# A change to a kernel

A Trainium2 kernel in raw Bass. Each change is traced through the code before it is run; then its result is given, and at the end why.

## The inputs

From the reference program:

~~~python
kernel_name = 'mk_conv_preact_d4_conv_nchw128_9a80d5'
~~~

The reference program's inputs, by name, type and shape:

~~~text
x: float32 [128, 128, 16, 16]
L0_conv_gamma1: float32 [128]
L0_conv_beta1: float32 [128]
L0_conv_gamma2: float32 [128]
L0_conv_beta2: float32 [128]
L0_conv_w1: float32 [128, 128, 3, 3]
L0_conv_w2: float32 [128, 128, 3, 3]
L0_conv_pat1: float32 [3, 3]
L0_conv_pat2: float32 [3, 3]
L1_conv_lk_channel: float32 [64, 64, 1, 1]
L1_conv_lk_spatial: float32 [64, 1, 13, 13]
L1_conv_w1: float32 [16, 64]
L1_conv_b1: float32 [16]
L1_conv_w2: float32 [576, 16]
L1_conv_b2: float32 [576]
L2_conv_Wg: float32 [128, 128]
L2_conv_bg: float32 [128]
L2_conv_Wth: float32 [128, 128]
L2_conv_bth: float32 [128]
L2_conv_Wph: float32 [128, 128]
L2_conv_bph: float32 [128]
L2_conv_Wo: float32 [128, 128]
L2_conv_bo: float32 [128]
L3_conv_g_pos: float32 [3, 128, 128, 3, 3]
L3_conv_g_neg: float32 [3, 128, 128, 3, 3]
L3_conv_bias: float32 [128]
L3_conv_input_factor: float32 []
L3_conv_output_factor: float32 []
~~~

## The kernel

This version passes the check below. Parts that the changes do not touch are left out, as marked.

~~~python
from contextlib import ExitStack
import numpy as np
import concourse.bass as bass
from concourse import mybir
ALU = mybir.AluOpType
ACT = mybir.ActivationFunctionType
F32 = mybir.dt.float32
F16 = mybir.dt.float16
BF16 = mybir.dt.bfloat16
I32 = mybir.dt.int32
I16 = mybir.dt.int16
U8 = mybir.dt.uint8
AX_X = mybir.AxisListType.X
AX_XY = mybir.AxisListType.XY
RMAX = bass.bass_isa.ReduceOp.max
P = 128
NB = 128
HW = 16
PIX = HW * HW
TS_ = 2
NT = NB // TS_
COLS = TS_ * PIX
XCH = 4
XQ = 8
CPG = 4
PD = 64
TAPS = 9
KK = 13
TROWS = HW + HW // 2
TCOLS = TROWS * HW
FROWS = 2 * HW - 1
CCH = 8
NCH = PD // CCH
QA = 15.0
MAGIC = 12582912.0
EPS = 1e-5
DACL = 127.0
VMAX, CUBIC = 0.6, 0.1
C1 = VMAX / DACL * 1024.0
C3 = CUBIC * (VMAX / DACL) ** 3 * 1024.0
FVS = 1024.0
ADCS = 0.01 * 256.0
QMAX = 16.0 * 256.0
NG3 = 3
WPR = 4
GNS = 10
YSTEPS = CCH * TAPS
TAP_ORDER = [4, 0, 1, 2, 3, 5, 6, 7, 8]
def shifted(d):
    lo, hi = max(0, -d), HW - max(0, d)
    return slice(lo, hi), slice(lo + d, hi + d)
def pipeline(eng, n, unroll, peel, lag, step):
    for s in range(peel):
        step(s, s % unroll, s // unroll)
    with eng.Fori(peel // unroll, n // unroll) as i:
        for j in range(unroll):
            step(i * unroll + j, j, i)
    for s in range(n, n + lag):
        step(s, s % unroll, s // unroll)
def used_before(i, j, unroll, lag, ring):
    return i * (unroll // ring) + (j - lag) // ring
def live(t, n):
    return not isinstance(t, int) or 0 <= t < n
def wait(eng, sem, value):
    if not isinstance(value, int) or value > 0:
        eng.wait_ge(sem, value)
def build(nc, d):
    with ExitStack() as ctx:
        def sb(name, shape, dt=F32):
            return ctx.enter_context(nc.sbuf_tensor(name, shape, dt))
        def sem(name):
            return ctx.enter_context(nc.semaphore(name))
        x1_dram = nc.dram_tensor("x1_scratch", (P, NB, PIX), F32, kind="Internal").ap()
        xm_dram = nc.dram_tensor("xm_scratch", (NB, PD, PIX), F32, kind="Internal").ap()
        y_dram = nc.dram_tensor("y_scratch", (NB, PD, PIX), F32, kind="Internal").ap()
# ... lines 76 to 79 left out
        X = sb("X", [P, NB, PIX])
        ident = sb("ident", [P, P])
# ... lines 82 to 129 left out
        used = [0]
        def carve(n):
            used[0] += n
            assert used[0] <= NB * PIX
            return xflat[:, used[0] - n:used[0]]
        GW, UW = NG3 * TAPS * P, NG3 * 3 * WPR * P
        uhi = carve(UW // 2).bitcast(F16).rearrange("p (t m o) -> p t m o", m=WPR, o=P)
        ulo = carve(UW // 2).bitcast(F16).rearrange("p (t m o) -> p t m o", m=WPR, o=P)
        kern = carve(PD * TAPS)
        xmt = carve(2 * CCH * PIX).rearrange("p (r c q) -> p r c q", r=2, c=CCH)
        yt = carve(2 * CCH * PIX).rearrange("p (r c q) -> p r c q", r=2, c=CCH)
        shared = used[0]
        band = carve(2 * CCH * TCOLS).rearrange("p (r c q) -> p r c q", r=2, c=CCH)
        xt = carve(2 * 2 * NB).rearrange("p (r h b) -> p r h b", r=2, h=2)
        gpos = carve(GW)
        uw = carve(UW)
        gneg = uw[:, 0:GW]
        used[0] = shared
        th, ph, vv, tg, tu, xb, q1, dac, k2 = (carve(COLS) for _ in range(9))
        yy = carve(2 * COLS).rearrange("p (r q) -> p r q", r=2)
        g2 = carve(2 * COLS).rearrange("p (r b q) -> p r b q", r=2, b=TS_)
        ex = carve(2 * COLS).rearrange("p (b h m) -> p b h m", b=TS_, h=2)
        pt = carve(2 * COLS).rearrange("p (b h n) -> p b h n", b=TS_, h=2)
        mm = carve(4 * COLS).rearrange("p (r m b y x) -> p r m b y x", r=2, m=WPR, b=TS_, x=HW)
        ss = carve(2 * COLS).rearrange("p (r m b y x) -> p r m b y x", r=2, m=2, b=TS_, x=HW)
        ri = carve(NG3 * COLS // 2).bitcast(I16).rearrange("p (g q) -> p g q", g=NG3)
        ki = carve(COLS // 2).bitcast(I16)
# ... lines 157 to 164 left out
        bank = ctx.enter_context(nc.psum_tensor("bank", [P, 8, COLS], F32))
        def img(ap):
            return ap.rearrange("p b (y x) -> p b y x", y=HW)
        s = {n: sem(n) for n in [
            "s_wld", "s_gld", "s_const0", "s_const", "s_tanh", "s_wchain", "s_wmax", "s_wmaxall", "s_wready", "s_gmax", "s_gmaxall",
            "s_gready", "s_flag", "s_wv", "s_wvc", "s_small", "s_mld",
            "s_xst", "s_tab", "s_gmean", "s_gvar", "s_rstd", "s_bn1v", "s_bn1r", "s_coef1",
            "s_u1", "s_h1", "s_conv1", "s_keep1", "s_bn1s", "s_bn2v", "s_bn2r", "s_coef2",
            "s_u2", "s_h2", "s_conv2", "s_xr", "s_xa", "s_x1", "s_st", "s_stc", "s_grp", "s_grc", "s_pow", "s_coef", "s_cfc",
            "s_pooled", "s_g1", "s_mix", "s_mixev", "s_xp",
            "s_hid", "s_gelu", "s_one", "s_kps", "s_kern",
            "s_gsub", "s_gscale", "s_gexp", "s_xt", "s_xtc", "s_toe", "s_y", "s_ybank",
            "s_x2", "s_gn2", "s_grp2", "s_pow2", "s_g2", "s_proj", "s_thph", "s_v", "s_f", "s_mx", "s_ex", "s_rc", "s_pn",
            "s_tr", "s_pt", "s_wy", "s_tg", "s_u", "s_x3", "s_gn3", "s_grp3", "s_pow3", "s_rb3", "s_dac", "s_ki", "s_k2",
            "s_fv", "s_vf", "s_vhi", "s_vlo", "s_conv3", "s_mm", "s_ss", "s_yy", "s_clamp", "s_r12", "s_sum", "s_xb", "s_o", "s_fac",
        ]}
        held = {e.engine: sem(f"s_held_{n}") for n, e in (("act", nc.scalar), ("dve", nc.vector), ("pool", nc.gpsimd), ("pe", nc.tensor))}
        def settled(eng):
            eng.sem_inc(held[eng.engine], 1)
        xld = [sem(f"s_xld{k}") for k in range(XQ)]
        xin_ld = [sem(f"s_xin{k}") for k in range(4)]
        x1_st = [sem(f"s_x1st{k}") for k in range(4)]
        xm_st = [sem(f"s_xmst{k}") for k in range(2)]
        xmt_ld = [sem(f"s_xmt{k}") for k in range(2)]
        band_ld = [sem(f"s_band{k}") for k in range(2)]
        y_st = [sem(f"s_yst{k}") for k in range(2)]
        fx_ld = [sem(f"s_fx{k}") for k in range(4)]
        fy_ld = [sem(f"s_fy{k}") for k in range(2)]
        o_st = [sem(f"s_ost{k}") for k in range(2)]
        block = ctx.enter_context(nc.Block())
        @block.sync
        def _(sp):
            sp.dma_start(pats[:, 0, :], d["pat1"].to_broadcast([P, TAPS])).then_inc(s["s_wld"], 16)
            sp.dma_start(pats[:, 1, :], d["pat2"].to_broadcast([P, TAPS])).then_inc(s["s_wld"], 16)
            for n in range(4):
                sp.dma_start(bnp[:, n:n + 1], d["bn"][n]).then_inc(s["s_wld"], 16)
            sp.dma_start(wbuf[:, 0:TAPS, :], d["w1"]).then_inc(s["s_wld"], 16)
            sp.dma_start(wbuf[:, TAPS:2 * TAPS, :], d["w2"]).then_inc(s["s_wld"], 16)
            with sp.Fori(0, NB // XCH // XQ) as i:
                for k in range(XQ):
                    c = i * (XQ * XCH) + k * XCH
                    sp.wait_ge(s["s_xst"], i * (XQ * XCH) + 1)
                    sp.dma_start(X[:, bass.ds(c, XCH), :], x_cb[:, bass.ds(c, XCH), :]).then_inc(xld[k], 16)
            for ap, src in [(mixw, "mixw"), (w1t, "lw1t"), (b1c, "lb1"), (w2t[0:16, :], "lw2t"), (w2t[16:17, :], "lb2"),
                            (wgs, "wg"), (wot, "wot"), (wtht, "wtht"), (wpht, "wpht")]:
                sp.dma_start(ap[:, :], d[src]).then_inc(s["s_mld"], 16)
            for n, v in enumerate(["bg", "bth", "bph", "bo", "bias3"]):
                sp.dma_start(vecs[:, n:n + 1], d[v]).then_inc(s["s_mld"], 16)
            sp.dma_start(vecs[:, 5:6], d["inf"].to_broadcast([P, 1])).then_inc(s["s_mld"], 16)
            sp.dma_start(vecs[:, 6:7], d["outf"].to_broadcast([P, 1])).then_inc(s["s_mld"], 16)
            sp.wait_ge(s["s_flag"], 1)
            def step(t, j, i):
                if live(t, NT):
                    wait(sp, s["s_x1"], t - 3)
                    sp.dma_start(xin[:, j % 4], x_cb[:, bass.ds(t * TS_, TS_), :]).then_inc(xin_ld[j % 4], 16)
                q = t - 5
                if live(q, NT):
                    sp.wait_ge(s["s_xp"], 2 * q + 2)
                    sp.dma_start(x1_dram[:, bass.ds(q * TS_, TS_), :], x1[:, (j - 5) % 4]).then_inc(x1_st[(j - 5) % 4], 16)
                    sp.wait_ge(s["s_mixev"], q + 1)
                    sp.dma_start(xm_ob[:, bass.ds(q * TS_, TS_), :], xms[:, (j - 5) % 2]).then_inc(xm_st[(j - 5) % 2], 16)
            pipeline(sp, NT, 4, 8, 5, step)
        @block.gpsimd
        def _(pool):
            pool.memset(ident[:], 0.0)
            pool.memset(group[:], 1.0 / CPG)
            pool.memset(neghalf[:], -0.5).then_inc(s["s_const0"], 1)
            pool.wait_ge(s["s_const0"], 1)
            pool.affine_select(out=ident[:], in_=ident[:], compare_op=ALU.not_equal, fill=1.0, base=0,
                               pattern=[[-1, P]], channel_multiplier=1).then_inc(s["s_const0"], 1)
            gv = group[:].rearrange("c (g r) -> c g r", r=CPG)
            pool.affine_select(out=gv, in_=gv, compare_op=ALU.is_ge, fill=0.0, base=0,
                               pattern=[[-CPG, P // CPG], [0, CPG]], channel_multiplier=1).then_inc(s["s_const0"], 1)
            pool.wait_ge(s["s_const0"], 3)
            pool.affine_select(out=gv, in_=gv, compare_op=ALU.is_ge, fill=0.0, base=CPG - 1,
                               pattern=[[CPG, P // CPG], [0, CPG]], channel_multiplier=-1).then_inc(s["s_const"], 1)
            for n in range(2):
                pool.wait_ge(s["s_wmax"], n + 1)
                pool.partition_all_reduce(wred[:, 2 + n:3 + n], wred[:, n:n + 1], P, RMAX).then_inc(s["s_wmaxall"], 1)
            pool.wait_ge(s["s_wmax"], 3)
            pool.partition_all_reduce(wred[:, 9:10], wred[:, 8:9], P, RMAX).then_inc(s["s_wmaxall"], 1)
            pool.wait_ge(s["s_gvar"], 1)
            pool.tensor_tensor(tab[:, 6, :], tab[:, 5, :], neghalf[:], ALU.pow).then_inc(s["s_rstd"], 1)
            pool.wait_ge(s["s_bn1v"], 1)
            pool.tensor_tensor(col[:, 2:3], col[:, 1:2], neghalf[:, 0:1], ALU.pow).then_inc(s["s_bn1r"], 1)
            pool.wait_ge(s["s_bn2v"], 1)
            pool.tensor_tensor(col[:, 6:7], col[:, 5:6], neghalf[:, 0:1], ALU.pow).then_inc(s["s_bn2r"], 1)
            def step(t, j, i):
                q = t - 2
                if live(q, NT):
                    k = (j - 2) % 4
                    pool.wait_ge(s["s_grc"], 3 * q + 3)
                    wait(pool, s["s_xp"], 2 * (q - 1))
                    pool.tensor_tensor(ra[:, k, :], ve[:, k, :], neghalf[:, 0:TS_], ALU.pow).then_inc(s["s_pow"], 1)
                q = t - 3
                if live(q, NT):
                    k = (j - 3) % 4
                    pool.wait_ge(s["s_coef"], q + 1)
                    if live(t - 2, NT):
                        pool.wait_ge(s["s_pow"], q + 2)
                    for b in range(TS_):
                        wait(pool, s["s_xp"], 2 * q + b)
                        settled(pool)
                        pool.tensor_scalar(x1[PD:P, k, b, :], x1[PD:P, k, b, :], ram[PD:P, k, b:b + 1], rb[PD:P, k, b:b + 1],
                                           ALU.mult, ALU.add).then_inc(s["s_xp"], 1)
            pipeline(pool, NT, 4, 8, 3, step)
        @block.scalar
        def _(act):
            act.wait_ge(s["s_wld"], 8 * 16)
            for n in range(2):
                w = wbuf[:, n * TAPS:(n + 1) * TAPS, :]
                nc.scalar.activation(w, w, ACT.Tanh).then_inc(s["s_tanh"], 1)
            def step(t, j, i):
                if live(t, NT):
                    if isinstance(t, int) and t == 0:
                        act.wait_ge(s["s_coef1"], 1)
                    wait(act, s["s_h1"], t - 1)
                    settled(act)
                    for b in range(TS_):
                        nc.scalar.activation(hu8[:, j % 2, b, :], X[:, bass.ds(t * TS_ + b, 1), :].rearrange("p a b -> p (a b)"),
                                             ACT.Relu, bias=b1[:, bass.ds(t * TS_ + b, 1)],
                                             scale=a1[:, bass.ds(t * TS_ + b, 1)]).then_inc(s["s_u1"], 1)
                q = t - 1
                if live(q, NT):
                    act.wait_ge(s["s_conv1"], q + 1)
                    settled(act)
                    nc.scalar.activation(X[:, bass.ds(q * TS_, TS_), :], bank[:, (j - 1) % 2, :].rearrange("p (b q) -> p b q", b=TS_),
                                         ACT.Copy).then_inc(s["s_keep1"], 1)
            pipeline(act, NT, 4, 8, 1, step)
            act.wait_ge(s["s_coef2"], 1)
            act.wait_ge(s["s_h1"], NT)
            act.wait_ge(s["s_keep1"], NT)
            def step(t, j, i):
                if live(t, NT):
                    wait(act, s["s_h2"], t - 1)
                    settled(act)
                    nc.scalar.activation(hu8[:, j % 2], X[:, bass.ds(t * TS_, TS_), :], ACT.Relu,
                                         bias=col[:, 8:9], scale=col[:, 7:8]).then_inc(s["s_u2"], 1)
                    act.wait_ge(xin_ld[j % 4], 16 * used_before(i, j, 4, 0, 4) + 16)
                    settled(act)
                    nc.scalar.activation(xin[:, j % 4, 1, :], xin[:, j % 4, 1, :], ACT.Identity,
                                         bias=b0[:, bass.ds(t * TS_ + 1, 1)], scale=a0p[:, bass.ds(t * TS_ + 1, 1)]).then_inc(s["s_xa"], 1)
                q = t - 3
                if live(q, NT):
                    k = (j - 3) % 4
                    act.wait_ge(s["s_coef"], q + 1)
                    wait(act, s["s_mix"], q - 1)
                    for b in range(TS_):
                        nc.scalar.activation(g1[:, (j - 3) % 2, b, :], x1[0:PD, k, b, :], ACT.Identity,
                                             bias=rb[0:PD, k, b:b + 1], scale=ra[0:PD, k, b:b + 1]).then_inc(s["s_g1"], 1)
                q = t - 4
                if live(q, NT):
                    act.wait_ge(s["s_mix"], q + 1)
                    wait(act, xm_st[j % 2], 16 * used_before(i, j, 4, 4, 2))
                    nc.scalar.activation(xms[:, j % 2].rearrange("p a b -> p (a b)"), bank[0:PD, 4 + j % 2, :],
                                         ACT.Copy).then_inc(s["s_mixev"], 1)
            pipeline(act, NT, 4, 8, 4, step)
            act.wait_ge(s["s_hid"], 1)
            act.wait_ge(s["s_one"], 1)
            nc.scalar.activation(hid[0:16, :], bank[0:16, 6, 0:NB], ACT.Gelu, bias=b1c[:, 0:1]).then_inc(s["s_gelu"], 1)
            act.wait_ge(s["s_kps"], 1)
            act.wait_ge(s["s_u2"], NT)
            for h in range(2):
                nc.scalar.activation(kern[:, h * 288:(h + 1) * 288], bank[:, h, 0:288], ACT.Copy).then_inc(s["s_kern"], 1)
        def conv(pe, out, h, n, exact, done):
            o, r = img(out), img(h)
            for i, tap in enumerate(TAP_ORDER):
# ... lines 332 to 334 left out
                if i == 0:
                    with pe.If(exact > 0):
                        for part in (wmid, wlo):
                            for tap in TAP_ORDER:
                                (yo, yi), (xo, xi) = shifted(tap // 3 - 1), shifted(tap % 3 - 1)
                                nc.tensor.matmul(o[:, :, yo, xo], part[:, n, tap, :], r[:, :, yi, xi], start=False,
                                                 stop=False, skip_group_check=True)
            ins.then_inc(done, 1)
        @block.tensor
        def _(pe):
            pe.wait_ge(s["s_const"], 1)
            pe.wait_ge(s["s_tab"], 3)
            nc.tensor.matmul(bank[:, 7, 0:NB], group[:], tab[:, 0, :], start=True, stop=True).then_inc(s["s_gmean"], 1)
            pe.wait_ge(s["s_tab"], 5)
            nc.tensor.matmul(bank[:, 7, NB:2 * NB], group[:], tab[:, 4, :], start=True, stop=True).then_inc(s["s_gmean"], 1)
            pe.wait_ge(s["s_flag"], 1)
            residual = pe.value_load(flag[0:1, 0:1])
            def step(t, j, i):
                if live(t, NT):
                    pe.wait_ge(s["s_h1"], t + 1)
                    wait(pe, s["s_keep1"], t - 1)
                    conv(pe, bank[:, j % 2, :].rearrange("p (b q) -> p b q", b=TS_), hbf[:, j % 2], 0, residual, s["s_conv1"])
            pipeline(pe, NT, 4, 8, 0, step)
            pe.wait_ge(s["s_keep1"], NT)
            pe.wait_ge(s["s_mld"], 16 * 16)
            def step(t, j, i):
                if live(t, NT):
                    pe.wait_ge(s["s_h2"], t + 1)
                    wait(pe, s["s_x1"], t - 1)
                    conv(pe, bank[:, j % 2, :].rearrange("p (b q) -> p b q", b=TS_), hbf[:, j % 2], 1, residual, s["s_conv2"])
                q = t - 3
                if live(q, NT):
                    pe.wait_ge(s["s_g1"], 2 * q + 2)
                    wait(pe, s["s_mixev"], q - 1)
                    settled(pe)
                    nc.tensor.matmul(bank[0:PD, 4 + (j - 3) % 2, :].rearrange("p (a b) -> p a b", a=TS_), mixw[:], g1[:, (j - 3) % 2],
                                     start=True, stop=True).then_inc(s["s_mix"], 1)
                q = t - 1
                if live(q, NT):
                    pe.wait_ge(s["s_st"], q + 1)
                    wait(pe, s["s_grc"], 3 * (q - 1) + 1)
                    nc.tensor.matmul(bank[:, 7, 0:2 * TS_], group[:], mv[:, (j - 1) % 4].rearrange("p a b -> p (a b)"),
                                     start=True, stop=True).then_inc(s["s_grp"], 1)
            pipeline(pe, NT, 4, 8, 3, step)
            pe.wait_ge(s["s_pooled"], NT)
            nc.tensor.matmul(bank[0:16, 6, 0:NB], w1t[:], pooled[0:PD, :], start=True, stop=True).then_inc(s["s_hid"], 1)
            pe.wait_ge(s["s_gelu"], 1)
            for h in range(2):
                ins = nc.tensor.matmul(bank[:, h, 0:288], hid[:], w2t[:, h * 288:(h + 1) * 288], start=True, stop=True)
            ins.then_inc(s["s_kps"], 1)
            nc.tensor.matmul(bank[:, 2, 0:P], wgs[:], wot[:], start=True, stop=True)
            nc.tensor.matmul(bank[:, 3, 0:1], wot[:], vecs[:, 0:1], start=True, stop=True).then_inc(s["s_wv"], 1)
        @block.vector
        def _(dve):
            V = nc.vector
            chain = [0]
            def link(ins):
                chain[0] += 1
                ins.then_inc(s["s_wchain"], 1)
                dve.wait_ge(s["s_wchain"], chain[0])
# ... lines 395 to 419 left out
            with dve.Fori(0, NB // XCH // XQ) as i:
                for k in range(XQ):
                    dve.wait_ge(xld[k], i * 16 + 16)
                    for b in range(XCH):
                        n = i * (XQ * XCH) + k * XCH + b
                        V.bn_stats(st1[:, bass.ds(n, 1), :].rearrange("p a b -> p (a b)"),
                                   X[:, bass.ds(n, 1), :].rearrange("p a b -> p (a b)")).then_inc(s["s_xst"], 1)
            dve.wait_ge(s["s_xst"], NB + 1)
            link(V.memset(col[:], 0.0))
            me, mo, ce, co = st1[:, :, 1], st1[:, :, 4], st1[:, :, 2], st1[:, :, 5]
            T = [tab[:, n, :] for n in range(8)]
# ... lines 431 to 463 left out
            def step(t, j, i):
                if live(t, NT):
                    dve.wait_ge(s["s_u1"], 2 * t + 2)
                    wait(dve, s["s_conv1"], t - 1)
                    V.tensor_scalar(hbf[:, j % 2], hu8[:, j % 2], QA, None, ALU.min).then_inc(s["s_h1"], 1)
                q = t - 1
                if live(q, NT):
                    dve.wait_ge(s["s_keep1"], q + 1)
                    V.bn_stats(st2[:, bass.ds(q, 1), :].rearrange("p a b -> p (a b)"),
                               X[:, bass.ds(q * TS_, TS_), :].rearrange("p a b -> p (a b)")).then_inc(s["s_bn1s"], 1)
            pipeline(dve, NT, 4, 8, 1, step)
            dve.wait_ge(s["s_bn1s"], NT)
# ... lines 476 to 482 left out
            def step(t, j, i):
                q, r, c = t - 1, t - 2, t - 3
                k1, k2, k3 = (j - 1) % 4, (j - 2) % 4, (j - 3) % 4
                if live(t, NT):
                    dve.wait_ge(s["s_u2"], t + 1)
                    wait(dve, s["s_conv2"], t - 1)
                    V.tensor_scalar(hbf[:, j % 2], hu8[:, j % 2], QA, None, ALU.min).then_inc(s["s_h2"], 1)
                if live(c, NT):
                    dve.wait_ge(s["s_pow"], c + 1)
                    V.scalar_tensor_tensor(rb[:, k3, :], gm[:, k3, :, 0], -1.0, ra[:, k3, :], ALU.mult, ALU.mult).then_inc(s["s_cfc"], 1)
                    V.tensor_tensor(sq[:, k3, :], mv[:, k3, :, 0], ra[:, k3, :], ALU.mult).then_inc(s["s_cfc"], 1)
                    V.tensor_scalar(ram[:, k3, :], ra[:, k3, :], 1.0, None, ALU.add).then_inc(s["s_coef"], 1)
                if live(q, NT):
                    dve.wait_ge(s["s_xr"], q + 1)
                    dve.wait_ge(s["s_xa"], q + 1)
                    dve.wait_ge(s["s_conv2"], q + 1)
                    wait(dve, x1_st[k1], 16 * used_before(i, j, 4, 1, 4))
                    wait(dve, s["s_g1"], 2 * (q - 3))
                    V.scalar_tensor_tensor(x1[:, k1].rearrange("p a b -> p (a b)"), bank[:, (j - 1) % 2, :], 1.0 / QA ** 2,
                                           xin[:, k1].rearrange("p a b -> p (a b)"), ALU.mult, ALU.add).then_inc(s["s_x1"], 1)
                if live(c, NT):
                    dve.wait_ge(s["s_cfc"], 2 * c + 2)
                    V.tensor_tensor(pooled[:, bass.ds(c * TS_, TS_)], sq[:, k3, :], rb[:, k3, :], ALU.add).then_inc(s["s_pooled"], 1)
                if live(r, NT):
                    dve.wait_ge(s["s_grp"], r + 1)
                    V.tensor_copy(gm[:, k2].rearrange("p a b -> p (a b)"), bank[:, 7, 0:2 * TS_]).then_inc(s["s_grc"], 1)
                if live(q, NT):
                    dve.wait_ge(s["s_x1"], q + 1)
                    for b in range(TS_):
                        V.bn_stats(bst[:, k1, b, :], x1[:, k1, b, :]).then_inc(s["s_stc"], 1)
                if live(r, NT):
                    dve.wait_ge(s["s_grc"], 3 * r + 1)
                    V.tensor_tensor(sq[:, k2, :], gm[:, k2, :, 0], gm[:, k2, :, 0], ALU.mult).then_inc(s["s_grc"], 1)
                if live(q, NT):
                    dve.wait_ge(s["s_stc"], 5 * q + 1)
                    settled(dve)
                    V.bn_aggr(mv[:, k1, 0, :], bst[:, k1, 0, :]).then_inc(s["s_stc"], 1)
                    dve.wait_ge(s["s_stc"], 5 * q + 2)
                    settled(dve)
                    V.bn_aggr(mv[:, k1, 1, :], bst[:, k1, 1, :]).then_inc(s["s_stc"], 1)
                if live(r, NT):
                    dve.wait_ge(s["s_grc"], 3 * r + 2)
                    V.scalar_tensor_tensor(ve[:, k2, :], gm[:, k2, :, 1], EPS, sq[:, k2, :], ALU.add, ALU.subtract).then_inc(s["s_grc"], 1)
                if live(t, NT):
                    dve.wait_ge(xin_ld[j % 4], 16 * used_before(i, j, 4, 0, 4) + 16)
                    V.tensor_scalar(xin[:, j % 4, 0, :], xin[:, j % 4, 0, :], a0p[:, bass.ds(t * TS_, 1)],
                                    b0[:, bass.ds(t * TS_, 1)], ALU.mult, ALU.add).then_inc(s["s_xr"], 1)
                if live(q, NT):
                    dve.wait_ge(s["s_stc"], 5 * q + 4)
                    V.tensor_tensor(sq[:, k1, :], mv[:, k1, :, 0], mv[:, k1, :, 0], ALU.mult).then_inc(s["s_stc"], 1)
                    dve.wait_ge(s["s_stc"], 5 * q + 5)
                    V.tensor_tensor(mv[:, k1, :, 1], mv[:, k1, :, 1], sq[:, k1, :], ALU.add).then_inc(s["s_st"], 1)
            pipeline(dve, NT, 4, 8, 3, step)
            dve.wait_ge(s["s_wv"], 1)
            V.tensor_copy(wvt[:], bank[:, 2, 0:P])
            link(V.tensor_tensor(hb5[:], bank[:, 3, 0:1], vecs[:, 3:4], ALU.add))
            V.tensor_scalar(hb5[:], hb5[:], 0.5, None, ALU.mult).then_inc(s["s_wvc"], 1)
        @block.sync
        def _(sp):
            for k in range(2):
                sp.wait_ge(xm_st[k], 16 * NT // 2)
            sp.wait_ge(s["s_u2"], NT)
            sp.dma_start(gpos, d["gpos"].rearrange("p a b -> p (a b)")).then_inc(s["s_gld"], 16)
            sp.dma_start(gneg, d["gneg"]).then_inc(s["s_gld"], 16)
            def step(t, j, i):
                if live(t, NCH):
                    k = j % 2
                    wait(sp, s["s_y"], YSTEPS * (t - 1))
                    sp.dma_start(xmt[:, k], xm_dram[:, bass.ds(t * CCH, CCH), :]).then_inc(xmt_ld[k], 16)
                    for yi in range(HW // 2):
                        lo = (HW // 2 - 1 - yi) * HW
                        sp.dma_start(band[yi * HW:(yi + 1) * HW, k], d["band"][:, bass.ds(t * CCH, CCH), lo:lo + TCOLS]) \
                            .then_inc(band_ld[k], 16)
                q = t - 1
                if live(q, NCH):
                    sp.wait_ge(s["s_y"], YSTEPS * (q + 1))
                    sp.dma_start(y_dram[:, bass.ds(q * CCH, CCH), :], yt[:, (j - 1) % 2]).then_inc(y_st[(j - 1) % 2], 16)
            pipeline(sp, NCH, 2, 2, 1, step)
        @block.tensor
        def _(pe):
            def step(t, j, i):
                if live(t, PD):
                    k, c = j // CCH, j % CCH
                    if c == 0:
                        pe.wait_ge(xmt_ld[k], 16 * used_before(i, k, 2, 0, 2) + 16)
                    wait(pe, s["s_xtc"], t - 1)
                    for h in range(2):
                        ins = nc.tensor.transpose(bank[:, 4 + j % 2, h * NB:(h + 1) * NB], xmt[:, k, c, h * P:(h + 1) * P], ident[:])
                    ins.then_inc(s["s_xt"], 1)
                q = t - 1
                if live(q, PD):
                    jq = (j - 1) % (2 * CCH)
                    k, c = jq // CCH, jq % CCH
                    if c == 0:
                        pe.wait_ge(band_ld[k], 16 * (HW // 2) * (used_before(i, j, 2 * CCH, 1, 2 * CCH) + 1))
                    pe.wait_ge(s["s_xtc"], q + 1)
                    wait(pe, s["s_ybank"], q - 1)
                    for h in range(2):
                        ins = nc.tensor.matmul(bank[:, jq % 2, 0:PIX], xt[:, jq % 2, h, :],
                                               band[:, k, c, (1 - h) * P:(1 - h) * P + PIX], start=(h == 0), stop=(h == 1))
                    ins.then_inc(s["s_toe"], 1)
            pe.wait_ge(s["s_kern"], 2)
            pe.wait_ge(s["s_wvc"], 1)
            pipeline(pe, PD, 2 * CCH, 2 * CCH, 1, step)
        @block.scalar
        def _(act):
            def step(t, j, i):
                if live(t, PD):
                    act.wait_ge(s["s_xt"], t + 1)
                    wait(act, s["s_toe"], t - 1)
                    nc.scalar.activation(xt[:, j % 2].rearrange("p h b -> p (h b)"), bank[:, 4 + j % 2, 0:2 * NB],
                                         ACT.Copy).then_inc(s["s_xtc"], 1)
            pipeline(act, PD, 4, 4, 0, step)
        @block.gpsimd
        def _(pool):
            pool.wait_ge(s["s_gld"], 2 * 16)
            pool.tensor_tensor(gpos, gpos, gneg, ALU.subtract).then_inc(s["s_gsub"], 1)
            pool.wait_ge(s["s_gmax"], 1)
            pool.partition_all_reduce(wred[:, 11:12], wred[:, 10:11], P, RMAX).then_inc(s["s_gmaxall"], 1)
            pool.wait_ge(s["s_gscale"], 1)
            pool.tensor_scalar(gpos, gpos, wred[:, 13:14], FVS, ALU.mult, ALU.mult).then_inc(s["s_gsub"], 1)
            g = gpos.rearrange("p (t x o) -> p t x o", x=3, o=P)
            u = uw.rearrange("p (t m o) -> p t m o", m=WPR, o=P)
            pool.wait_ge(s["s_gsub"], 2)
            pool.tensor_copy(u[:, :, 0, :], g[:, :, 0, :])
            pool.tensor_copy(u[:, :, 3, :], g[:, :, 2, :])
            pool.tensor_tensor(u[:, :, 1, :], g[:, :, 0, :], g[:, :, 2, :], ALU.add).then_inc(s["s_gsub"], 1)
            pool.wait_ge(s["s_gsub"], 3)
            pool.tensor_tensor(u[:, :, 2, :], u[:, :, 1, :], g[:, :, 1, :], ALU.subtract).then_inc(s["s_gsub"], 1)
            pool.wait_ge(s["s_gsub"], 4)
            pool.tensor_tensor(u[:, :, 1, :], u[:, :, 1, :], g[:, :, 1, :], ALU.add).then_inc(s["s_gsub"], 1)
            pool.wait_ge(s["s_gsub"], 5)
            pool.tensor_scalar(u[:, :, 1:3, :], u[:, :, 1:3, :], 0.5, 1.0, ALU.mult, ALU.mult).then_inc(s["s_gsub"], 1)
            pool.wait_ge(s["s_gsub"], 6)
            pool.tensor_copy(uhi, u).then_inc(s["s_gsub"], 1)
            pool.wait_ge(s["s_gsub"], 7)
            pool.tensor_tensor(ulo, u, uhi, ALU.subtract).then_inc(s["s_gready"], 1)
        @block.vector
        def _(dve):
            V = nc.vector
            def step(t, j, i):
                if live(t, PD // 2):
                    if isinstance(t, int) and t == 1:
                        dve.wait_ge(s["s_gsub"], 1)
                        V.tensor_reduce(wred[:, 10:11], gpos, AX_X, ALU.max, apply_absolute_value=True).then_inc(s["s_gmax"], 1)
                    if isinstance(t, int) and t == 2:
                        dve.wait_ge(s["s_gmaxall"], 1)
                        V.tensor_scalar(wred[:, 11:12], wred[:, 11:12], 1e-30, 1e30, ALU.max, ALU.min).then_inc(s["s_gexp"], 1)
                        dve.wait_ge(s["s_gexp"], 1)
                        V.tensor_scalar(wred[:, 12:13].bitcast(I32), wred[:, 11:12].bitcast(I32), 0x7F800000, None,
                                        ALU.bitwise_and).then_inc(s["s_gexp"], 1)
                        dve.wait_ge(s["s_gexp"], 2)
                        V.tensor_scalar(wred[:, 14:15], wred[:, 12:13], ADCS / FVS / FVS, None, ALU.mult)
                        V.reciprocal(wred[:, 13:14], wred[:, 12:13]).then_inc(s["s_gscale"], 1)
                    k, c = j * 2 // CCH, j * 2 % CCH
                    if c == 0:
                        dve.wait_ge(xmt_ld[k], 16 * used_before(i, k, 2, 0, 2) + 16)
                        wait(dve, y_st[k], 16 * used_before(i, k, 2, 0, 2))
                    for n, tap in enumerate(TAP_ORDER):
                        (yo, yi), (xo, xi) = shifted(tap // 3 - 1), shifted(tap % 3 - 1)
                        for e in range(2):
                            src = xmt[:, k, c + e, :].rearrange("p (y x) -> p y x", y=HW)[:, yi, xi]
                            dst = yt[:, k, c + e, :].rearrange("p (y x) -> p y x", y=HW)[:, yo, xo]
                            if n == 0:
                                dve.wait_ge(s["s_toe"], 2 * t + e + 1)
                                add = bank[:, e, 0:PIX].rearrange("p (y x) -> p y x", y=HW)
                            else:
                                dve.wait_ge(s["s_y"], 2 * TAPS * t + 2 * n + e - 1)
                                add = dst
                            ins = V.scalar_tensor_tensor(dst, src, kern[:, bass.ds(t * (2 * TAPS) + e * TAPS + tap, 1)], add,
                                                         ALU.mult, ALU.add)
                            ins.then_inc(s["s_y"], 1)
                        if n == 0:
                            dve.wait_ge(s["s_y"], 2 * TAPS * t + 2)
                            dve.sem_inc(s["s_ybank"], 2)
            dve.wait_ge(s["s_kern"], 2)
            pipeline(dve, PD // 2, CCH, CCH, 0, step)
        fx, fy, x3, fo = xin, g1, x1, xp
        @block.sync
        def _(sp):
            for k in range(2):
                sp.wait_ge(y_st[k], 16 * NCH // 2)
            for k in range(4):
                sp.wait_ge(x1_st[k], 16 * NT // 4)
            sp.wait_ge(s["s_xp"], TS_ * NT)
            sp.wait_ge(s["s_mix"], NT)
            def step(t, j, i):
                if live(t, NT):
                    wait(sp, s["s_x3"], t - 3)
                    sp.dma_start(fx[:, j % 4], x1_dram[:, bass.ds(t * TS_, TS_), :]).then_inc(fx_ld[j % 4], 16)
                    wait(sp, s["s_x2"], t - 1)
                    sp.dma_start(fy[:, j % 2], y_cb[:, bass.ds(t * TS_, TS_), :]).then_inc(fy_ld[j % 2], 16)
                q = t - 5
                if live(q, NT):
                    sp.wait_ge(s["s_o"], q + 1)
                    sp.dma_start(out_cb[:, bass.ds(q * TS_, TS_), :], fo[:, (j - 5) % 2]).then_inc(o_st[(j - 5) % 2], 16)
            pipeline(sp, NT, 4, 8, 5, step)
            for k in range(2):
                sp.wait_ge(o_st[k], 16 * NT // 2)
        def turn(j, lag, g):
            return (NG3 * ((j - lag) % 4) + g) % 2
        @block.gpsimd
        def _(pool):
            def step(t, j, i):
                q, u, w = t - 1, t - 2, t - 3
                def inner(c, lag, g):
                    if live(c, NT):
                        r, n = turn(j, lag, g), NG3 * c + g
                        pool.wait_ge(s["s_mm"], n + 1)
                        wait(pool, s["s_yy"], 2 * (n - 1))
                        pool.tensor_tensor(ss[:, r, 0], mm[:, r, 1], mm[:, r, 2], ALU.add).then_inc(s["s_ss"], 1)
                        pool.tensor_tensor(ss[:, r, 1], mm[:, r, 1], mm[:, r, 2], ALU.subtract).then_inc(s["s_ss"], 1)
                if live(t, NT):
                    pool.wait_ge(fx_ld[j % 4], 16 * used_before(i, j, 4, 0, 4) + 16)
                    pool.wait_ge(fy_ld[j % 2], 16 * used_before(i, j, 4, 0, 2) + 16)
                    pool.tensor_tensor(fx[0:PD, j % 4], fx[0:PD, j % 4], fy[:, j % 2], ALU.add).then_inc(s["s_x2"], 1)
                inner(w, 3, 1)
                if live(t, NT):
                    pool.wait_ge(s["s_gn2"], GNS * t + 9)
                    pool.tensor_tensor(ra[:, j % 2, :], ve[:, j % 2, :], neghalf[:, 0:TS_], ALU.pow).then_inc(s["s_pow2"], 1)
                inner(w, 3, 2)
                inner(u, 2, 0)
                if live(q, NT):
                    k = 2 + (j - 1) % 2
                    pool.wait_ge(s["s_gn3"], GNS * q + 9)
                    pool.tensor_tensor(ra[:, k, :], ve[:, k, :], neghalf[:, 0:TS_], ALU.pow).then_inc(s["s_pow3"], 1)
            pipeline(pool, NT, 4, 8, 3, step)
        @block.scalar
        def _(act):
            def step(t, j, i):
                q, u, w = t - 1, t - 2, t - 3
                def currents(c, lag, g):
                    if live(c, NT):
                        r, n = turn(j, lag, g), NG3 * c + g
                        act.wait_ge(s["s_conv3"], n + 1)
                        wait(act, s["s_yy"], 2 * (n - 1))
                        nc.scalar.activation(mm[:, r].rearrange("p m b y x -> p (m b y x)"),
                                             bank[:, 2 * r:2 * r + 2, :].rearrange("p k q -> p (k q)"), ACT.Copy,
                                             scale=wred[:, 14:15]).then_inc(s["s_mm"], 1)
                if live(q, NT):
                    act.wait_ge(s["s_proj"], 3 * q + 1)
# ... lines 724 to 727 left out
                if live(u, NT):
                    act.wait_ge(s["s_ki"], u + 1)
                    nc.scalar.activation(k2, ki, ACT.Square, scale=C3 ** 0.5).then_inc(s["s_k2"], 1)
                currents(w, 3, 1)
                if live(q, NT):
                    act.wait_ge(s["s_proj"], 3 * q + 3)
                    wait(act, s["s_wy"], q)
                    nc.scalar.activation(vv, bank[:, 6, :], ACT.Copy).then_inc(s["s_v"], 1)
                if live(u, NT):
                    act.wait_ge(s["s_vf"], 4 * u + 4)
                    wait(act, s["s_conv3"], NG3 * (u - 1))
                    nc.scalar.activation(vhi[:, (j - 2) % 2].rearrange("p m b y x -> p (m b y x)"),
                                         vf.rearrange("p m b y x -> p (m b y x)"), ACT.Copy).then_inc(s["s_vhi"], 1)
                if live(q, NT):
                    for b in range(TS_):
# ... lines 743 to 749 left out
                if live(q, NT):
                    for b in range(TS_):
                        act.wait_ge(s["s_tr"], 2 * q + b + 1)
                        wait(act, s["s_wy"], q)
                        nc.scalar.activation(pt[:, b].rearrange("p h n -> p (h n)"), bank[:, 5 + b, :], ACT.Copy).then_inc(s["s_pt"], 1)
                if live(t, NT):
                    k = j % 2
                    act.wait_ge(s["s_gn2"], GNS * t + 10)
                    wait(act, s["s_u"], t - 1)
                    for b in range(TS_):
                        nc.scalar.activation(g2[:, k, b, :], fx[:, j % 4, b, :], ACT.Identity, bias=rb[:, k, b:b + 1],
                                             scale=ra[:, k, b:b + 1]).then_inc(s["s_g2"], 1)
                if live(q, NT):
                    act.wait_ge(s["s_wy"], q + 1)
                    wait(act, s["s_u"], q)
                    nc.scalar.activation(tg, bank[:, 7, :], ACT.Tanh, bias=hb5[:, 0:1], scale=0.5).then_inc(s["s_tg"], 1)
                currents(u, 2, 0)
                if live(u, NT):
# ... lines 768 to 770 left out
                if live(q, NT):
                    act.wait_ge(s["s_rb3"], q + 1)
                    wait(act, s["s_ki"], q)
                    for b in range(TS_):
                        nc.scalar.activation(dac[:, b * PIX:(b + 1) * PIX], x3[:, (j - 1) % 4, b, :], ACT.Identity,
                                             bias=rb3[:, b:b + 1], scale=ra3[:, b:b + 1]).then_inc(s["s_dac"], 1)
            act.wait_ge(s["s_gready"], 1)
            act.wait_ge(s["s_toe"], PD)
            pipeline(act, NT, 4, 8, 3, step)
        @block.tensor
# ... lines 781 to 865 left out
        def _(dve):
            V = nc.vector
            def group_stats(x, k, c, t):
                for b in range(TS_):
                    V.bn_stats(bst[:, k, b, :], x[:, b, :]).then_inc(c, 1)
                for b in range(TS_):
                    dve.wait_ge(c, GNS * t + b + 1)
                    settled(dve)
                    V.bn_aggr(mv[:, k, b, :], bst[:, k, b, :]).then_inc(c, 1)
                dve.wait_ge(c, GNS * t + 4)
                V.tensor_tensor(sq[:, k, :], mv[:, k, :, 0], mv[:, k, :, 0], ALU.mult).then_inc(c, 1)
                dve.wait_ge(c, GNS * t + 5)
                V.tensor_tensor(mv[:, k, :, 1], mv[:, k, :, 1], sq[:, k, :], ALU.add).then_inc(c, 1)
            def group_var(src, k, c, t):
                V.tensor_copy(gm[:, k].rearrange("p a b -> p (a b)"), src).then_inc(c, 1)
                dve.wait_ge(c, GNS * t + 7)
                V.tensor_tensor(sq[:, k, :], gm[:, k, :, 0], gm[:, k, :, 0], ALU.mult).then_inc(c, 1)
                dve.wait_ge(c, GNS * t + 8)
                V.scalar_tensor_tensor(ve[:, k, :], gm[:, k, :, 1], EPS, sq[:, k, :], ALU.add, ALU.subtract).then_inc(c, 1)
# ... lines 885 to 887 left out
                def adc(c, lag, g):
                    if live(c, NT):
                        r, n = turn(j, lag, g), NG3 * c + g
                        y = yy[:, r].rearrange("p (b y e x) -> p e b y x", b=TS_, e=2, x=HW)
                        dve.wait_ge(s["s_ss"], 2 * n + 2)
                        wait(dve, s["s_clamp"], n - 1)
                        V.tensor_tensor(y[:, 0], mm[:, r, 0], ss[:, r, 0], ALU.add).then_inc(s["s_yy"], 1)
                        V.tensor_tensor(y[:, 1], ss[:, r, 1], mm[:, r, 3], ALU.subtract).then_inc(s["s_yy"], 1)
                        dve.wait_ge(s["s_yy"], 2 * n + 2)
                        V.tensor_scalar(ri[:, g, :], yy[:, r], QMAX, -QMAX, ALU.min, ALU.max).then_inc(s["s_clamp"], 1)
# ... lines 898 to 978 left out
def kernel(**inputs):
# ... lines 980 to 988 left out
    lo = HW - 1 - KK // 2
    frame[:, lo:lo + KK, lo:lo + KK] = a["L1_conv_lk_spatial"][:, 0, ::-1, ::-1]
    band = _np.stack([frame[:, :, HW - 1 - xi:2 * HW - 1 - xi] for xi in range(HW)], 0)
# ... lines 992 to 1007 left out
    for name, v in laid.items():
        arrays[f"in_{name}"] = _np.ascontiguousarray(v)
        d[name] = nc.dram_tensor(f"in_{name}", v.shape, _mybir.dt.from_np(v.dtype), kind="ExternalInput").ap()
    d["bn"] = [d[f"bn{n}"] for n in range(4)]
    d["out"] = nc.dram_tensor("out", (NB, P, PIX), F32, kind="ExternalOutput").ap()
# ... lines 1013 to 1016 left out
~~~

## The check

Each version is built for the chip and then run in the instruction-level simulator with its race detector on. The run must end, and the outputs must be finite and agree with the reference within bounds. A version can fail by a data race, a semaphore race, a deadlock, NaN or inf, wrong values, a read of memory that it has not written, or a refusal by the build. The simulator fills memory that was never written with NaN and refuses most reads of bytes that still belong to an earlier tile.

## Change 1, to the kernel above

~~~diff
--- before.py
+++ after.py
@@ -44,7 +44,10 @@
 NG3 = 3
 WPR = 4
 GNS = 10
-YSTEPS = CCH * TAPS
+DVE_TAPS = [4, 0, 2, 5, 6, 8]
+PE_TAPS = [1, 3, 7]
+DTAPS, ETAPS = len(DVE_TAPS), len(PE_TAPS)
+YSTEPS = CCH * DTAPS
 TAP_ORDER = [4, 0, 1, 2, 3, 5, 6, 7, 8]
 def shifted(d):
     lo, hi = max(0, -d), HW - max(0, d)
@@ -141,9 +144,12 @@
         shared = used[0]
         band = carve(2 * CCH * TCOLS).rearrange("p (r c q) -> p r c q", r=2, c=CCH)
         xt = carve(2 * 2 * NB).rearrange("p (r h b) -> p r h b", r=2, h=2)
+        band_free = -(-used[0] // COLS)
         gpos = carve(GW)
         uw = carve(UW)
+        gpos_free = -(-used[0] // COLS)
         gneg = uw[:, 0:GW]
+        diag = carve(2 * ETAPS * P).rearrange("p (r e b) -> p r e b", r=2, e=ETAPS)
         used[0] = shared
         th, ph, vv, tg, tu, xb, q1, dac, k2 = (carve(COLS) for _ in range(9))
         yy = carve(2 * COLS).rearrange("p (r q) -> p r q", r=2)
@@ -173,7 +179,7 @@
             "s_u2", "s_h2", "s_conv2", "s_xr", "s_xa", "s_x1", "s_st", "s_stc", "s_grp", "s_grc", "s_pow", "s_coef", "s_cfc",
             "s_pooled", "s_g1", "s_mix", "s_mixev", "s_xp",
             "s_hid", "s_gelu", "s_one", "s_kps", "s_kern",
-            "s_gsub", "s_gscale", "s_gexp", "s_xt", "s_xtc", "s_toe", "s_y", "s_ybank",
+            "s_gsub", "s_gscale", "s_gexp", "s_xt", "s_xtc", "s_diag", "s_toe", "s_y", "s_ybank",
             "s_x2", "s_gn2", "s_grp2", "s_pow2", "s_g2", "s_proj", "s_thph", "s_v", "s_f", "s_mx", "s_ex", "s_rc", "s_pn",
             "s_tr", "s_pt", "s_wy", "s_tg", "s_u", "s_x3", "s_gn3", "s_grp3", "s_pow3", "s_rb3", "s_dac", "s_ki", "s_k2",
             "s_fv", "s_vf", "s_vhi", "s_vlo", "s_conv3", "s_mm", "s_ss", "s_yy", "s_clamp", "s_r12", "s_sum", "s_xb", "s_o", "s_fac",
@@ -192,6 +198,11 @@
         fy_ld = [sem(f"s_fy{k}") for k in range(2)]
         o_st = [sem(f"s_ost{k}") for k in range(2)]
         block = ctx.enter_context(nc.Block())
+        def load_band(sp, t, k):
+            for yi in range(HW // 2):
+                lo = (HW // 2 - 1 - yi) * HW
+                sp.dma_start(band[yi * HW:(yi + 1) * HW, k], d["band"][:, bass.ds(t * CCH, CCH), lo:lo + TCOLS]) \
+                    .then_inc(band_ld[k], 16)
         @block.sync
         def _(sp):
             sp.dma_start(pats[:, 0, :], d["pat1"].to_broadcast([P, TAPS])).then_inc(s["s_wld"], 16)
@@ -214,6 +225,13 @@
             sp.dma_start(vecs[:, 6:7], d["outf"].to_broadcast([P, 1])).then_inc(s["s_mld"], 16)
             sp.wait_ge(s["s_flag"], 1)
             def step(t, j, i):
+                if isinstance(t, int) and t == NT:
+                    for k in range(2):
+                        sp.wait_ge(s["s_u2"], band_free)
+                        load_band(sp, k, k)
+                    sp.wait_ge(s["s_u2"], gpos_free)
+                    sp.dma_start(gpos, d["gpos"].rearrange("p a b -> p (a b)")).then_inc(s["s_gld"], 16)
+                    sp.dma_start(gneg, d["gneg"]).then_inc(s["s_gld"], 16)
                 if live(t, NT):
                     wait(sp, s["s_x1"], t - 3)
                     sp.dma_start(xin[:, j % 4], x_cb[:, bass.ds(t * TS_, TS_), :]).then_inc(xin_ld[j % 4], 16)
@@ -541,18 +559,13 @@
         def _(sp):
             for k in range(2):
                 sp.wait_ge(xm_st[k], 16 * NT // 2)
-            sp.wait_ge(s["s_u2"], NT)
-            sp.dma_start(gpos, d["gpos"].rearrange("p a b -> p (a b)")).then_inc(s["s_gld"], 16)
-            sp.dma_start(gneg, d["gneg"]).then_inc(s["s_gld"], 16)
             def step(t, j, i):
                 if live(t, NCH):
                     k = j % 2
                     wait(sp, s["s_y"], YSTEPS * (t - 1))
                     sp.dma_start(xmt[:, k], xm_dram[:, bass.ds(t * CCH, CCH), :]).then_inc(xmt_ld[k], 16)
-                    for yi in range(HW // 2):
-                        lo = (HW // 2 - 1 - yi) * HW
-                        sp.dma_start(band[yi * HW:(yi + 1) * HW, k], d["band"][:, bass.ds(t * CCH, CCH), lo:lo + TCOLS]) \
-                            .then_inc(band_ld[k], 16)
+                    if not (isinstance(t, int) and t < 2):
+                        load_band(sp, t, k)
                 q = t - 1
                 if live(q, NCH):
                     sp.wait_ge(s["s_y"], YSTEPS * (q + 1))
@@ -578,8 +591,16 @@
                     pe.wait_ge(s["s_xtc"], q + 1)
                     wait(pe, s["s_ybank"], q - 1)
                     for h in range(2):
-                        ins = nc.tensor.matmul(bank[:, jq % 2, 0:PIX], xt[:, jq % 2, h, :],
-                                               band[:, k, c, (1 - h) * P:(1 - h) * P + PIX], start=(h == 0), stop=(h == 1))
+                        nc.tensor.matmul(bank[:, jq % 2, 0:PIX], xt[:, jq % 2, h, :],
+                                         band[:, k, c, (1 - h) * P:(1 - h) * P + PIX], start=(h == 0), stop=False,
+                                         skip_group_check=True)
+                    pe.wait_ge(s["s_diag"], ETAPS * (q + 1))
+                    x = xmt[:, k, c, :].rearrange("p (y x) -> p y x", y=HW)
+                    o = bank[:, jq % 2, 0:PIX].rearrange("p (y x) -> p y x", y=HW)
+                    for e, tap in enumerate(PE_TAPS):
+                        (yo, yi), (xo, xi) = shifted(tap // 3 - 1), shifted(tap % 3 - 1)
+                        ins = nc.tensor.matmul(o[:, yo, xo], diag[:, jq % 2, e, :], x[:, yi, xi], start=False,
+                                               stop=(e == ETAPS - 1), skip_group_check=True)
                     ins.then_inc(s["s_toe"], 1)
             pe.wait_ge(s["s_kern"], 2)
             pe.wait_ge(s["s_wvc"], 1)
@@ -592,10 +613,15 @@
                     wait(act, s["s_toe"], t - 1)
                     nc.scalar.activation(xt[:, j % 2].rearrange("p h b -> p (h b)"), bank[:, 4 + j % 2, 0:2 * NB],
                                          ACT.Copy).then_inc(s["s_xtc"], 1)
+                    for e, tap in enumerate(PE_TAPS):
+                        nc.scalar.activation(diag[:, j % 2, e, :], ident[:], ACT.Copy,
+                                             scale=kern[:, bass.ds(t * TAPS + tap, 1)]).then_inc(s["s_diag"], 1)
+            act.wait_ge(s["s_kern"], 2)
             pipeline(act, PD, 4, 4, 0, step)
         @block.gpsimd
         def _(pool):
             pool.wait_ge(s["s_gld"], 2 * 16)
+            pool.wait_ge(s["s_xp"], TS_ * NT)
             pool.tensor_tensor(gpos, gpos, gneg, ALU.subtract).then_inc(s["s_gsub"], 1)
             pool.wait_ge(s["s_gmax"], 1)
             pool.partition_all_reduce(wred[:, 11:12], wred[:, 10:11], P, RMAX).then_inc(s["s_gmaxall"], 1)
@@ -638,7 +664,7 @@
                     if c == 0:
                         dve.wait_ge(xmt_ld[k], 16 * used_before(i, k, 2, 0, 2) + 16)
                         wait(dve, y_st[k], 16 * used_before(i, k, 2, 0, 2))
-                    for n, tap in enumerate(TAP_ORDER):
+                    for n, tap in enumerate(DVE_TAPS):
                         (yo, yi), (xo, xi) = shifted(tap // 3 - 1), shifted(tap % 3 - 1)
                         for e in range(2):
                             src = xmt[:, k, c + e, :].rearrange("p (y x) -> p y x", y=HW)[:, yi, xi]
@@ -647,13 +673,13 @@
                                 dve.wait_ge(s["s_toe"], 2 * t + e + 1)
                                 add = bank[:, e, 0:PIX].rearrange("p (y x) -> p y x", y=HW)
                             else:
-                                dve.wait_ge(s["s_y"], 2 * TAPS * t + 2 * n + e - 1)
+                                dve.wait_ge(s["s_y"], 2 * DTAPS * t + 2 * n + e - 1)
                                 add = dst
                             ins = V.scalar_tensor_tensor(dst, src, kern[:, bass.ds(t * (2 * TAPS) + e * TAPS + tap, 1)], add,
                                                          ALU.mult, ALU.add)
                             ins.then_inc(s["s_y"], 1)
                         if n == 0:
-                            dve.wait_ge(s["s_y"], 2 * TAPS * t + 2)
+                            dve.wait_ge(s["s_y"], 2 * DTAPS * t + 2)
                             dve.sem_inc(s["s_ybank"], 2)
             dve.wait_ge(s["s_kern"], 2)
             pipeline(dve, PD // 2, CCH, CCH, 0, step)
~~~

### Trace

1. The diff, in order.
 - Constants: `DVE_TAPS` (6), `PE_TAPS` (3), and `YSTEPS` goes from 72 to 48.
 - Carves: adds `band_free`, `gpos_free` and the new buffer `diag`.
 - Semaphores: adds `s_diag`.
 - `load_band` becomes a helper. The first sync block preloads band chunks 0 and 1, `gpos` and `gneg` at `t == NT`. The second sync block loses `s_u2 >= NT` and the first two band loads.
 - PE: the Toeplitz group in bank 0/1 gains three diagonal matmuls.
 - ScalarE: writes `diag`, with a wait on `s_kern`.
 - Pool: gains a wait on `s_xp`.
 - VectorE: loops over six taps, with new `s_y` targets.

2. Tap cover. `DVE_TAPS` {4,0,2,5,6,8} and `PE_TAPS` {1,3,7} are disjoint and together hold all of 0..8. Tap 4, the unshifted one, is still first on VectorE, so its n=0 write covers all of `dst`.

3. Offsets in `xflat`, in fp32 columns.
 - uhi and ulo end at 4608, kern at 5184, xmt at 9280, yt at 13376 (`shared`).
 - band is 2·8·384 = 6144 and ends at 19520; xt ends at 20032, so `band_free` = ceil(39.125) = 40.
 - gpos (3456) ends at 23488 and uw (4608) at 28096, so `gpos_free` = ceil(54.875) = 55.
 - diag, 2·3·128 = 768, ends at 28864, below 32768.

4. Can the early DMAs overwrite X before it is read? Conv2's ScalarE read of tile t covers columns 512t..512t+511 and increments `s_u2`.
 - `s_u2 >= 40` means columns 0..20479 are read, and band stops at 19520.
 - `s_u2 >= 55` covers 0..28159, while gpos and gneg stop at 26944. All of uw stops at 28096, so the pool's later writes to uw are covered too.
 - VectorE's printed readers of X, the `bn_stats` calls, finish before `s_coef2`, which ScalarE awaits before the first `s_u2`. `s_keep1 >= NT` is awaited there as well. The loads are ordered.

5. Does the preload run once, and can it block? `pipeline(sp, NT, 4, 8, 5, step)` gives integers 0..7, symbolic values, then 64..68. Only 64 equals `NT`. By then sync has passed `s_xp >= 118` for q=58 at t=63, which already implies more than 55 `s_u2` increments. It cannot block there.

6. Band counts. The second sync pipeline peels t=0,1 and skips both loads. Its loop runs symbolic t=2..7, where `isinstance(t, int)` is false, so those chunks load.
 - Each chunk adds 8·16 = 128 to `band_ld[k]`. PE waits for 128 at q=0 on slot 0, 128 at q=8 on slot 1, 256 at q=16.
 - The load of chunk 2 waits for `s_y >= 48`, which is chunk 0 finished by VectorE and therefore past PE's wait on 128. Increments for the next round cannot meet an earlier wait.

7. What did the removed `s_u2 >= NT` guard in the second sync block? The xmt loads hit columns 5184..9279. The remaining `xm_st` wait needs all 64 stores; store 63 needs `s_mixev`, hence mix, g1, x1, conv2 and `s_h2` for tile 63, which follow `s_u2` = 64. That chain replaces it. The yt and kern writes follow ScalarE's own `s_u2 >= NT` and `s_kern`.

8. Pool. `s_gld >= 32` is both DMAs in full. `s_xp >= 128` counts the pool's own 64·2 increments, all issued earlier, so it ends. VectorE's wait on `s_gsub` at t=1 depends only on these.

9. Who writes diag and its inputs?
 - `ident` is finished by pool before `s_const`; PE waits for that, and ScalarE hears of it through `s_conv1`.
 - `kern` is ScalarE's own output; the added `act.wait_ge(s["s_kern"], 2)` closes the same-engine read after write.
 - The index `t * TAPS + tap` equals VectorE's `t * 18 + e * 9 + tap` for channel 2t+e.
 - Columns 28096..28863 lie in X tiles 54..56, all read before ScalarE's wait for `s_u2 >= NT`.
 - A Copy with a `[P,1]` scale is used already with `wred[:, 14:15]`, and dynamic slices serve as scales with `a1`. The operands are legal.

10. Reuse of a diag slot. At t=2 ScalarE waits for `s_toe >= 1`, so channel 0's last matmul is complete before slot 0 is rewritten. At t=63 it waits for 62, which is channels 0..61. `s_toe` sits on the last diagonal matmul, and the Trainium skill's TensorE page says MATMULs complete in program order, so the earlier readers are done too. Slot parity agrees: `j % 2` in an unroll of 4 and `jq % 2` in an unroll of 16.

11. Deadlock through `s_diag`? PE at step t transposes channel t, then for q=t-1 waits for `s_diag >= 3t`. ScalarE step t-1 supplies that after `s_xt >= t` and `s_toe >= t-2`, both already produced by PE steps up to t-1. For t=1: `s_diag` 3 comes from ScalarE step 0, needing only `s_xt` 1. The last, q=63, needs 192 = 64·3. No cycle appears.

12. PE accumulation. h=0 has `start=True` over columns 0..255, setting their bits; h=1 and the taps add. The PSUM page says a matmul without the first flag adds where the bit is set, and every tap's sub-rectangle lies inside 0..255. Tap 1 writes rows 1..15 from rows 0..14; tap 3 columns 1..15 from 0..14; tap 7 rows 0..14 from 1..15. `diag` has batch on both axes and xmt has batch on partitions, so out[b] gains kern[b]·x[b]. The conv code also accumulates shifted rectangles with `skip_group_check=True`; its main matmul lines are left out.

13. PE's new read of xmt. The transposes of the same slot waited on `xmt_ld`. The refill waits for `s_y >= 48(t-1)`, which needs `s_toe` of every channel in chunk t-2, so the diagonal reads are over. In the PSUM bank, PE writes channel q only after `s_ybank >= q-1`; q=2 needs pair 0, which gives 2. VectorE reads after `s_toe`.

14. `s_y`. A pair adds 12 and a chunk of four pairs adds 48 = `YSTEPS`. At n, e the previous write to `dst` is number 12t + 2(n-1) + e + 1 = 12t + 2n + e - 1, as coded. At t=31, n=5, e=1 the wait is 382, and the total is 384.

15. Later tenants of diag's bytes. The printed last-phase carves end at 26176; lines 157 to 164 are left out and may reach 28096. ScalarE waits for `s_toe >= PD` before that phase, and VectorE has passed every `s_toe`. The remaining tensor block is left out.

16. Weighing. No fault was found. The riskiest access is the early DMA of band and gpos into X while conv2 ends, closed by `sp.wait_ge(s["s_u2"], band_free)` and the `gpos_free` wait. The diag slots come next, closed by `wait(act, s["s_toe"], t - 1)`. The forecast is a pass, with residual doubt in the unprinted lines.

Verdict before the run: it passes the check (chance of passing: 88 in 100).

### Result

The version passed the check.

## Why change 1 passed

A near version failed with a data race:

~~~text
RaceCondition: Serialization hazard (Pool instruction with Q7 core 0 reading SBUF partitions 64-79 then Pool instruction with Q7 core 4 reading SBUF partitions 64-79): the earlier instruction is Pool instruction #211 and engine Pool is only synchronized with Pool instructions through #210 when the current instruction issues; two Q7 cores both reading, or both writing, the same 16 SBUF partitions at the same time can corrupt data and hang the Pool engine (seen on trn2 hardware). Make the Pool engine wait for the earlier instruction's completion before it issues the current one.
Earlier instruction:
[cut]
~~~

From that version to this one:

~~~diff
--- before.py
+++ after.py
@@ -622,4 +622,5 @@
         def _(pool):
             pool.wait_ge(s["s_gld"], 2 * 16)
+            pool.wait_ge(s["s_xp"], TS_ * NT)
             pool.tensor_tensor(gpos, gpos, gneg, ALU.subtract).then_inc(s["s_gsub"], 1)
             pool.wait_ge(s["s_gmax"], 1)
~~~

The change could most easily have broken at Pool's change of phase. The last `x1[PD:P, ...]` `tensor_scalar` starts at partition 64, so its core 0 serves partitions 64-79. The gpos subtraction starts at partition 0, so its core 4 serves the same partitions. Nothing in Pool's program order keeps the cores apart; the GPSIMD skill page says consecutive Pool instructions are no barrier between cores.

In the passing kernel sync loaded gpos only after its own pipeline had waited for `s_xp` up to 2·63+2 = 128, so `s_gld` carried that order. The change issues the load at `t == NT`, when sync has waited only to 2·58+2 = 118. `s_gld` then no longer implies that the last scalings are complete.

The near version lacks only `pool.wait_ge(s["s_xp"], TS_ * NT)`. Its message names core 0 then core 4 on 64-79, with Pool synchronised through #210 and not #211. That fits: `wait(pool, s["s_xp"], 2 * q + b)` before the final scaling waits for 127, leaving only the 128th open. Core 0 serves 64-79 only for an operand that starts at partition 64, and in the printed Pool code only that scaling has one. The next Pool compute instruction is the subtraction. The added wait for 128 covers it. The rule on two cores is the message's.

The trace in hindsight. The steps that carry the pass are the offsets and `s_u2` thresholds in 3 and 4 (40 and 55), the diag reuse in 10, and the counts in 13 and 14, which recount as written.

Step 8 met the deciding line but asked only whether it ends: "`s_xp >= 128` counts the pool's own 64·2 increments". It did not ask what the wait protects, though step 5 had the telling number, 118. Step 16 accordingly ranked the early DMAs and diag first.

Steps 4, 12 and 15 leaned partly on left-out lines: the code before `s_coef2`, conv's main matmuls, and the later carves and tensor block. The pass settles those doubts for the simulator only; no chip run is shown.

To carry over. When a DMA is issued earlier, list every order its completion semaphore used to carry to the engine that waits on it, including Pool's own earlier instructions where the two operands start at different partitions.
